# A change to a kernel

A Trainium2 kernel in raw Bass. Each change is traced through the code before it is run; then its result is given, and at the end why.

## The inputs

The reference program's inputs, by name, type and shape:

~~~text
x: float32 [1, 128, 256]
ctx_1024: float32 [1, 12544, 256]
mask_SxS2_ik0: int32 [128, 12544]
mask_BxSxS2_ff0: float32 [1, 128, 12544]
L0_xattn_W: float32 [256, 512]
L0_xattn_b: float32 [256]
L0_attn_ln_g: float32 [256]
L0_attn_ln_b: float32 [256]
L0_attn_W_qkv: float32 [256, 768]
L0_attn_b_qkv: float32 [768]
L0_attn_W_gate: float32 [256, 256]
L0_attn_b_gate: float32 [256]
L0_attn_W_proj: float32 [256, 256]
L0_attn_b_proj: float32 [256]
L0_ffn_Wg: float32 [8, 256]
L0_ffn_W1: float32 [8, 704, 256]
L0_ffn_W2: float32 [8, 704, 256]
L0_ffn_W3: float32 [8, 256, 704]
L1_xattn_w_sim: float32 [768]
L1_xattn_b_sim: float32 [1]
L1_xattn_W_qv: float32 [1024, 256]
L1_xattn_b_qv: float32 [256]
L1_attn_Wk: float32 [256, 256]
L1_attn_Wq: float32 [256, 256]
L1_attn_Wv: float32 [256, 256]
L1_attn_Wu: float32 [256, 256]
L1_attn_kln_w: float32 [16]
L1_attn_kln_b: float32 [16]
L1_attn_qln_w: float32 [16]
L1_attn_qln_b: float32 [16]
L1_ffn_ln_gamma: float32 [256]
L1_ffn_ln_beta: float32 [256]
L1_ffn_fc1_q: int32 [256, 1024]
L1_ffn_fc1_scales: float32 [2, 1024]
L1_ffn_fc1_bias: float32 [1024]
L1_ffn_fc2_q: int32 [1024, 256]
L1_ffn_fc2_scales: float32 [8, 256]
L1_ffn_fc2_bias: float32 [256]
L2_xattn_Wq: float32 [256, 256]
L2_xattn_bq: float32 [256]
L2_xattn_Wk: float32 [256, 256]
L2_xattn_bk: float32 [256]
L2_xattn_Wv: float32 [256, 256]
L2_xattn_bv: float32 [256]
L2_xattn_Wo: float32 [256, 256]
L2_xattn_bo: float32 [256]
L2_attn_Wq: float32 [256, 256]
L2_attn_Wk: float32 [256, 256]
L2_attn_Wv: float32 [256, 256]
L2_attn_Wo: float32 [256, 256]
L2_ffn_gate_w: float32 [8, 256]
L2_ffn_expert_bias: float32 [8]
L2_ffn_w_up: float32 [8, 1024, 256]
L2_ffn_w_down: float32 [8, 256, 1024]
L3_xattn_Wq: float32 [256, 256]
L3_xattn_Wk: float32 [256, 256]
L3_xattn_Wv: float32 [256, 256]
L3_xattn_Wo: float32 [256, 256]
L3_attn_q: float32 [256]
L3_attn_k: float32 [256]
L3_attn_log_decay: float32 [16]
L3_attn_norm_weight: float32 [256]
L3_attn_o_w: float32 [256, 256]
L3_ffn_gate_w: float32 [8, 256]
L3_ffn_wi_gate: float32 [8, 1024, 256]
L3_ffn_wi_up: float32 [8, 1024, 256]
L3_ffn_wo: float32 [8, 256, 1024]
~~~

## The kernel

This version passes the check below. Parts that the changes do not touch are left out, as marked.

~~~python
from contextlib import ExitStack
import numpy as np
import concourse.bass as bass
import concourse.mybir as mybir
F32 = mybir.dt.float32
F32R = mybir.dt.float32r
I32 = mybir.dt.int32
ALU = mybir.AluOpType
ACT = mybir.ActivationFunctionType
X = mybir.AxisListType.X
P = 128
D = 256
KD = D // P
H = 16
DH = D // H
HH = H // KD
NP = H // 2
NK = 12544
TK = 128
HC = 896
CH = 2 * HC
NC = NK // CH
TC = CH // TK
TH = HC // TK
BANK = 512
E = 8
BIG = 3.0e38
MASKED = 1.0e30
CAPACITY = int(P / E * 1.25)
SLOTS = P // 2
assert 2 * CAPACITY <= SLOTS
LAYERS = ["L0x", "L0a", "L0f", "L1x", "L1a", "L1f", "L2x", "L2a", "L2f", "L3x", "L3a", "L3f"]
# ... lines 33 to 38 left out
PACKS = {
    "L0x": dict(w1=512, w2=512, b=256),
# ... lines 41 to 47 left out
    "L2f": dict(gate=16, bias=8),
# ... lines 49 to 54 left out
NORM2 = {"dve": ["var2", "x2", "x2T"], "pool": ["rstd2"], "pe": ["x2T_ps"], "act": []}
TAIL = {"dve": ["o", "oT"], "pool": [], "pe": ["oT_ps", "out"], "act": []}
def stage_lists(layers):
    lists = {e: [] for e in ("pe", "dve", "act", "pool")}
    def add(layer, **stages):
        for e, names in stages.items():
            lists[e] += [f"{layer}.{n}" for n in names]
    for layer in layers:
        add(layer, **(NORM if layer != "L3a" else {"dve": ["var", "xn"], "pool": ["rstd"]}))
        if layer == "L0x":
            add(layer, dve=["mean"], pe=["out"])
        elif layer == "L0a":
            add(layer, **NORM2)
            add(layer, pe=["gate_ps", "qkv_ps", "qkT_ps", *[f"A{b}" for b in range(4)], "num_ps"],
                dve=["g", "qk", "qblk", *[f"AT{b}" for b in range(4)]], act=["sig"])
            add(layer, **TAIL)
        elif layer == "L2a":
            add(layer, pe=["qkv_ps", "qkT_ps", *[f"A{b}" for b in range(4)], "num_ps"],
                dve=["neg", "qk", "qblk", *[f"AT{b}" for b in range(4)]], act=["elu"])
            add(layer, **TAIL)
        elif layer == "L1a":
            add(layer, pe=["qkv_ps", "qkT_ps", *[f"{n}{b}" for n in ("S", "turned") for b in range(4)], "num_ps"],
                dve=["var2", "qk", "kblk", *[f"sm{b}" for b in range(4)]],
                act=["std2", "p0", "p1", "pT0", "p2", "pT1", "p3", "pT2", "pT3"])
            add(layer, **TAIL)
            add(layer, dve=["w"])
        elif layer == "L3a":
# ... lines 82 to 89 stand in the diff
                act=["y0", "y1", "yT1"])
        elif layer in ("L2x", "L3x"):
            add(layer, pe=["q_ps", "qT_ps"], dve=["q", "q4"])
            if layer == "L3x":
                add(layer, dve=["abs", "onep", "ln", "decays"], act=["e", "ln1p", "decay"])
            add(layer, **TAIL)
        elif layer == "L0f":
            add(layer, pe=["logit"], dve=["weights"])
        elif layer == "L2f":
            add(layer, pe=["logit"], dve=["logit", "weights", "var3"], act=["prob"], pool=["rstd3"])
# ... lines 100 to 102 left out
        add(layer, dve=["end"])
    return lists
TB = CH // P
PAIRS = NC * NP
KEY_UNITS = CH // (HC // 2)
# ... lines 108 to 113 left out
KEPT = {"L2x": [0 if c == 1 else 7 if c in WHOLE else 2 for c in range(7)], "L3x": [0] * 7}
# ... lines 115 to 135 left out
        self.at = {u: i for i, u in enumerate(self.units)}
# ... lines 137 to 150 left out
HELD = [(c, b) for c in range(NC) for b in range(KEPT["L2x"][c])]
# ... lines 152 to 154 left out
HELD_AT = 4480
# ... lines 156 to 160 left out
def build(nc, a, layers=LAYERS):
    ctx = ExitStack()
    with ctx:
# ... lines 164 to 167 left out
        S4 = ctx.enter_context(nc.psum_tensor("S4", [P, 4, BANK], F32))
        T2 = ctx.enter_context(nc.psum_tensor("T2", [P, 2, BANK], F32))
        O2 = ctx.enter_context(nc.psum_tensor("O2", [P, 2, BANK], F32))
        S4f = S4[:, :, :].rearrange("p b n -> p (b n)")
# ... lines 172 to 175 left out
        x2T = sb("x2T", [P, KD, P])
# ... lines 177 to 182 left out
        arena = sb("arena", [P, NK])
        ctx_in = sb("ctx_in", [P, 2, KD, HC])
        sc = sb("sc", [P, 3, CH])
        pT_at = nc.sbuf_base
        pT2 = sb("pT", [P, 2 * CH])
        pT = pT2[:, 0:4 * BANK].rearrange("p (b n) -> p b n", b=4)
# ... lines 189 to 194 left out
        work = sb("work", [P, 1536])
# ... lines 196 to 199 left out
        at = KD * CH + 2 * TB * D
# ... lines 201 to 223 left out
        def expert_cols(layer, e, part):
# ... lines 225 to 227 left out
            at = e % n * (size if n == 3 else 3 * KD * 1024)
# ... lines 229 to 243 left out
        at = 0
# ... lines 245 to 249 left out
        def pk(layer, name, k=None):
            at = 0
# ... lines 252 to 255 left out
            piece = packs[LAYERS.index(layer) % 2][:, at:at + w]
            return piece.rearrange("p (k n) -> p k n", k=k) if k else piece
        def half_in(q):
            return ctx_in[:, q] if q < 2 else sc[:, q - 2, :].rearrange("p (k n) -> p k n", k=KD)
# ... lines 260 to 268 left out
        maxes, sums, row, row_max = take(14), take(14), take(1), take(1)
        gmax, bat, rec, prob = take(1), take(1), take(1), take(8)
        rank, both = take(8), take(16)
# ... lines 272 to 274 left out
        oc = work[:, 0:256]
        acc = work[:, 256:512]
# ... lines 277 to 281 left out
        def done(e, ins, name):
            assert STAGES[e][counted[e]] == name, (e, name, STAGES[e][counted[e]])
            counted[e] += 1
            ins.then_inc(stages[e], 1)
        def need(eng, e, name):
            eng.wait_ge(stages[e], STAGES[e].index(name) + 1)
# ... lines 288 to 292 left out
        owned = {"dve": 0, "act": 0}
        def packed(eng, layer):
            eng.wait_ge(pack_in[LAYERS.index(layer) % 2], 16 * (layers.index(layer) // 2 + 1))
        L = {}
        def sems(layer, *names):
            L[layer] = {n: sem(f"{layer}_{n}") for n in names}
        for layer in layers:
            if layer == "L0x":
                sems(layer, "first_in0", "first_in1", "first_in2", "second_in0", "second_in1", "second_in2",
# ... lines 302 to 308 stand in the diff
                     "keys_in10", "keys_in11", "s_ready", "s_taken", "p_ready", "t_ready", "t_dve", "t_act", "pv_done", "o_taken",
                     "delta", "alpha", "acc_taken", "finished", "early_in", "early_ready", "early_taken",
                     "held_in")
            elif layer == "L1f":
                sems(layer, "q_in")
            elif layer == "L3f":
                sems(layer, *[f"{n}_in{b}" for n in ("up", "down") for b in range(4)], "g_ready", "act_done", "h_ready",
                     "t_ready", "t_dve", "t_act", "y_ready", "y_taken")
            elif layer in FF:
                sems(layer, *[f"{n}_in{b}" for n in ("up", "down") for b in range(HELD_BUFFERS[layer])], "g_ready",
                     "act_done", "h_ready", "t_act", "y_ready", "y_taken")
        held_a = arena[:, HELD_AT:HELD_AT + IN_ARENA * 2 * D].rearrange("p (u n) -> p u n", n=2 * D)
        held_b = mask_bias[:, KD * D:KD * D + IN_MASK * 2 * D].rearrange("p (u n) -> p u n", n=2 * D)
        held_c = wide[:, 12288:12288 + IN_WIDE * 2 * D].rearrange("p (u n) -> p u n", n=2 * D)
        def held(of):
            n = HELD.index(of)
# ... lines 325 to 330 left out
        held_out = nc.dram_tensor("held_values", (P, len(HELD) * 2 * D), F32, kind="Internal").ap()
        held_out = held_out.rearrange("p (u n) -> p u n", n=2 * D)
        block = ctx.enter_context(nc.Block())
        @block.sync
        def _(sp):
# ... lines 336 to 342 left out
            def load_early_weights(of, s):
                at = sum(PACKS[of][n] for n in ("wq", "wk"))
                sp.dma_start(mask_bias[:, 0:KD * D], a[f"pack_{of}"][:, at:at + KD * D]).then_inc(s, 16)
# ... lines 346 to 348 left out
            if layers[0] != "L0x":
# ... lines 350 to 373 left out
            def dump_held(n):
# ... lines 375 to 378 left out
                for u in HELD[n * DUMPED:(n + 1) * DUMPED]:
                    sp.dma_start(held_out[:, HELD.index(u)], held(u)).then_inc(s["held_out"], 16)
            def load_early(of):
# ... lines 382 to 384 left out
                if of == "L3x":
                    sp.wait_ge(L["L2x"]["s_taken"], 4 * PAIRS)
                    load_early_weights(of, s["early_in"])
            for i, layer in enumerate(layers):
# ... lines 389 to 404 left out
                elif layer == "L1x":
                    s = L[layer]
                    def load_half(n, q):
                        if q < 2:
                            load_ctx(s[f"ctx_in{q}"], n, q)
                        else:
                            sp.dma_start(half_in(q), a["ctx_cols"][bass.ds(n, 1)].rearrange(
                                "a p k n -> p (a k) n")).then_inc(s[f"ctx_in{q}"], 16)
# ... lines 413 to 418 left out
                    with sp.Fori(1, NC // 2) as n:
                        for q in range(4):
                            sp.wait_ge(s["s_ready"], 4 * n + (q - 3))
                            load_half(4 * n + q, q)
                    for q in range(2):
                        sp.wait_ge(s["s_ready"], 2 * NC - 5 + q)
# ... lines 425 to 428 left out
                    for n in range(2 * NC):
                        if n >= 4:
                            sp.wait_ge(s["pv_ready"], n - 3)
                        load_nat(n)
                    sp.wait_ge(s["s_ready"], 2 * NC)
                    load_early("L2x")
                elif layer in ("L2x", "L3x"):
# ... lines 436 to 446 left out
                    def load_held(c):
                        n, units = HELD.index((c, 0)), plan.kept[c]
                        sp.wait_ge(L["L0x"]["held_out"], 16 * len(HELD))
                        if c >= 2:
                            sp.wait_ge(s["pv_done"], NP * (c - 1))
                        sp.dma_start(vv[:, c % 2, 0:2 * units, :].rearrange("p (u t) d -> p u (t d)", t=2),
                                     held_out[:, n:n + units]).then_inc(s["held_in"], 16)
# ... lines 454 to 457 left out
                    def load_keys(c, hf, half):
                        sp.wait_ge(s["t_dve"], plan.emptied(("K", c, hf, 2 * half + 1)))
                        if c:
                            sp.wait_ge(s["s_ready"], 2 * (NP * (c - 1) + NP // 2 * (hf + 1) - 1) + half + 1)
# ... lines 462 to 465 left out
                    def load_next_ctx(c, half):
                        if c + 1 >= NC:
                            return
                        sp.wait_ge(s["t_ready"], plan.at["K", c, 1, 2 * half + 1] + 1)
# ... lines 470 to 482 left out
                    if layer == "L2x":
                        sp.wait_ge(s["t_ready"], plan.at["K", NC - 1, 1, KEY_UNITS - 1] + 1)
                        load_early("L3x")
                    else:
                        need(sp, "pe", f"{layer}.q_ps")
                        sp.dma_start(packs[1][:, 0:sum(PACKS["L3f"].values())], a["pack_L3f"]).then_inc(pack_in[1], 16)
                        sp.wait_ge(s["s_ready"], 2 * (NP * (NC - 1) + NP // 2))
                        load_expert(0)
                        sp.wait_ge(s["s_ready"], 2 * PAIRS)
# ... lines 492 to 553 left out
        def _(pe):
            mm = nc.tensor.matmul
            def transposes(out, src, n, w=P):
                for t in range(n):
                    last = nc.tensor.transpose(out[0:w, t * P:(t + 1) * P], src[:, t * w:(t + 1) * w], ident)
                return last
            def product(out, lhsT, rhs, n=KD):
                for k in range(n):
                    last = mm(out, lhsT[:, k, :], rhs[:, k, :], start=(k == 0), stop=(k == n - 1))
                return last
            def warm(bank, n):
                for _ in range(n):
                    mm(bank[:, 0:P], ident, ident, start=True, stop=True)
            def early(of, b, bank, free=0):
# ... lines 568 to 572 left out
                for t in (2 * b, 2 * b + 1):
                    half, at = divmod(t, TB // 2)
# ... lines 575 to 578 left out
            def after(n, bank, free=0):
# ... lines 580 to 586 left out
                for t in (2 * b, 2 * b + 1):
                    part, at = divmod(t, TB // 2)
# ... lines 589 to 626 left out
            def tail(layer, wait):
# ... lines 628 to 633 left out
                else:
                    warm(S4[:, 0], wait)
# ... lines 636 to 643 left out
            def qkv(layer, src, wait):
# ... lines 645 to 647 left out
                elif layer == "L0a":
                    pe.wait_ge(L["L0x"]["after_taken"], 3)
# ... lines 650 to 660 left out
                warm(S4[:, 2], wait)
# ... lines 662 to 667 left out
            def cross(layer):
# ... lines 669 to 675 left out
                def key_unit(c, hf, nb):
                    u = ("K", c, hf, nb)
                    pe.wait_ge(s[f"ctx_in{nb // 2}"], 16 * (c + 1))
# ... lines 679 to 683 left out
                    last.then_inc(s["t_ready"], 1)
                def value_unit(c, b):
                    u = ("V", c, b)
                    pe.wait_ge(s[f"ctx_in{(2 * b + 1) // (TB // 2)}"], 16 * (c + 1))
                    bank_free(u)
                    for t in (2 * b, 2 * b + 1):
                        half, at = divmod(t, TB // 2)
# ... lines 691 to 693 left out
                    last.then_inc(s["t_ready"], 1)
                def scores(m, half):
# ... lines 696 to 698 left out
                    if m or half:
                        pe.wait_ge(s["s_taken"], 4 * m + 2 * half)
# ... lines 701 to 705 left out
                    last.then_inc(s["s_ready"], 1)
                def turn(m, g):
                    u = ("T", m, g)
                    if g == 0:
                        pe.wait_ge(s["p_ready"], 2 * m + 1)
                    if 4 * g < TB <= 4 * g + 3:
                        pe.wait_ge(s["p_ready"], 2 * m + 2)
                    bank_free(u)
                    for t in range(4):
                        i, b = divmod(4 * g + t, TB)
                        last = nc.tensor.transpose(ring(plan, u)[:, t * P:(t + 1) * P],
                                                   weights_of(2 * m + i)[:, b * P:(b + 1) * P], ident)
                    last.then_inc(s["t_ready"], 1)
                def multiply(m):
                    c, j = divmod(m, NP)
                    if j == 0:
                        if c == EARLY:
                            pe.wait_ge(s["early_taken"], VALUE_UNITS)
                        else:
                            if plan.kept[c]:
                                pe.wait_ge(s["held_in"], 16 * sum(1 for k in plan.kept[0:c + 1] if k))
                            if plan.kept[c] < VALUE_UNITS:
                                pe.wait_ge(s["t_act"], plan.emptied(("V", c, VALUE_UNITS - 1)))
                    if m % 2 == 0 and m:
                        pe.wait_ge(s["o_taken"], m // 2)
                    pe.wait_ge(s["t_dve"], plan.emptied(("T", m, 4)))
                    pe.wait_ge(s["t_act"], plan.emptied(("T", m, TURNS - 1)))
                    for t in range(2 * TB):
                        i, b = divmod(t, TB)
                        g = t % 4
                        at = (2 * (m % 2) + i) * P
                        last = mm(O2[32 * g:32 * g + 32, 1, at:at + P], vv[:, c % 2, b, j * 32:(j + 1) * 32],
                                  pT2[:, t * P:(t + 1) * P], start=(b < 4), stop=(b >= TB - 4))
                    last.then_inc(s["pv_done"], 1)
                def turn_quad(quad):
# ... lines 741 to 743 left out
                    transposes(ring(plan, u), o_sb, 4).then_inc(s["t_ready"], 1)
# ... lines 745 to 779 left out
            def dispatched(layer):
# ... lines 781 to 791 left out
                def up(p):
                    for j in range(2):
                        for i in range(2):
                            pe.wait_ge(s[f"up_in{(2 * p + i) % 4}"], 16 * (p // 2 + 1))
                        for n in range(2):
                            for k in range(KD):
                                for i in range(2):
                                    w = expert_up((2 * p + i) % 4).rearrange("p (j k n) -> p j k n", j=2, k=KD)
                                    at = (2 * p + i) * SLOTS
# ... lines 801 to 803 left out
                def turn(p):
                    pe.wait_ge(s["h_ready"], p + 1)
                    for j in range(2):
                        transposes(T2[:, j], hid[:, j * BANK:(j + 1) * BANK], 4).then_inc(s["t_ready"], 1)
                def down(p):
                    for i in range(2):
                        pe.wait_ge(s[f"down_in{(2 * p + i) % 4}"], 16 * (p // 2 + 1))
                    pe.wait_ge(s["t_dve"], p + 1)
                    pe.wait_ge(s["t_act"], p + 1)
# ... lines 813 to 836 left out
            def gated_dense(layer):
# ... lines 838 to 861 left out
                if layer == "L0f":
                    pe.wait_ge(L["L0x"]["after_taken"], len(AFTER))
# ... lines 864 to 868 left out
            def dense(layer):
# ... lines 870 to 879 left out
                def down(e):
# ... lines 881 to 883 left out
                    pe.wait_ge(s["t_act"], e + 1)
                    if e >= 2:
                        pe.wait_ge(s["y_taken"], e - 1)
                    product(O2[:, b, 0:D], hidden(b), w, E).then_inc(s["y_ready"], 1)
# ... lines 888 to 893 left out
            for layer in layers:
                norm(layer)
                packed(pe, layer)
                if layer == "L0x":
# ... lines 898 to 904 left out
                    for u, (c, b) in enumerate(PASSING):
                        first = bufs[c % 3].rearrange("p (h k n) -> p h k n", h=2, k=KD)[:, 0]
# ... lines 907 to 929 left out
                if layer in ("L0a", "L2a"):
# ... lines 931 to 933 left out
                    else:
                        after(6, T2[:, 1], 4)
                        after(7, O2[:, 1], 5)
                        pe.wait_ge(L["L0x"]["after_taken"], 6)
# ... lines 938 to 941 left out
                    else:
                        pe.wait_ge(L["L0x"]["after_taken"], 8)
# ... lines 944 to 950 left out
                elif layer == "L1a":
# ... lines 952 to 965 left out
                    for h in range(12, H):
                        last = mm(O2[:, 1, h * DH:(h + 1) * DH], matsT3[:, h, :], vaug[:, h, 0:DH],
# ... lines 968 to 970 left out
                elif layer == "L3a":
                    warm(S4[:, 0], 13)
                    need(pe, "dve", f"{layer}.V")
                    for h in range(H):
                        last = mm(O2[:, 1, h * DH:(h + 1) * DH], decays[:, h, :], vaug[:, h, 0:DH],
# ... lines 976 to 978 left out
                elif layer == "L1f":
                    norm2(layer)
                    need(pe, "dve", f"{layer}.x2T")
# ... lines 982 to 984 left out
                    for i in range(2):
                        done("pe", product(S4[:, i], x2T, w1[:, :, i * BANK:(i + 1) * BANK]), f"{layer}.z_ps{i}")
                    pe.wait_ge(L["L2x"]["early_taken"], VALUE_UNITS)
                    for i in range(2):
                        warm(T2[:, 0], 8 * i)
                        need(pe, "act", f"{layer}.y{i}")
                        done("pe", transposes(S4[:, 2 + i], hid[:, i * BANK:(i + 1) * BANK], 4), f"{layer}.yT_ps{i}")
                    for t in range(8):
                        if t % 4 == 0:
                            need(pe, "act" if t else "dve", f"{layer}.yT{t // 4}")
                        last = mm(O2[:, 0, 0:D], hidT[:, t, :], w2[:, t, :], start=(t == 0), stop=(t == 7))
# ... lines 996 to 998 left out
                elif layer in FF:
                    need(pe, "dve", f"{layer}.xT")
                    if layer == "L2f":
                        pe.wait_ge(L["L3x"]["early_taken"], VALUE_UNITS)
                    done("pe", product(O2[:, 0, 0:E], xT, pk(layer, "gate", KD)), f"{layer}.logit")
                    (dispatched if layer == "L3f" else dense if layer == "L2f" else gated_dense)(layer)
                elif layer == "L1x":
                    s = L[layer]
                    warm(O2[:, 1], 9)
# ... lines 1008 to 1062 stand in the diff
                    fT = arena[:, 1024:1024 + 768].rearrange("p (k n) -> p k n", k=6)
                    for k in range(8):
                        last = mm(O2[:, 1, 0:D], xT[:, k, :] if k < 2 else fT[:, k - 2, :], w[:, k, :],
                                  start=(k == 0), stop=(k == 7))
                    done("pe", last, f"{layer}.out")
        @block.scalar
        def _(act):
            def cross(layer):
                s = L[layer]
                plan = PLANS[layer]
                bias = pk(layer, "bk") if layer == "L2x" else None
                def key_unit(c, hf, nb):
                    u = ("K", c, hf, nb)
                    act.wait_ge(s["t_ready"], plan.at[u] + 1)
# ... lines 1077 to 1080 left out
                    dst = keys_hl[:, 0, nb * (HC // 2):(nb + 1) * (HC // 2)]
                    src = ring(plan, u)[:, 0:HC // 2]
                    if bias is None:
                        ins = nc.scalar.activation(dst, src, ACT.Copy)
                    else:
                        ins = nc.scalar.activation(dst, src, ACT.Identity, bias=bias[:, hf:hf + 1])
                    ins.then_inc(s["up_taken"], 1)
                def value_unit(c, b):
                    u = ("V", c, b)
                    act.wait_ge(s["t_ready"], plan.at[u] + 1)
                    if c >= 2:
                        act.wait_ge(s["pv_done"], NP * (c - 1))
                    nc.scalar.activation(vv[:, c % 2, 2 * b:2 * b + 2, :].rearrange("p t n -> p (t n)"), ring(plan, u),
                                         ACT.Copy).then_inc(s["t_act"], 1)
                def take_turned(m, g):
                    u = ("T", m, g)
                    act.wait_ge(s["t_ready"], plan.at[u] + 1)
                    if m:
                        act.wait_ge(s["pv_done"], m)
                    nc.scalar.activation(pT2[:, g * BANK:(g + 1) * BANK], ring(plan, u), ACT.Copy).then_inc(s["t_act"], 1)
                def take_quad(quad):
                    act.wait_ge(s["pv_done"], 2 * (quad + 1))
                    if quad:
                        act.wait_ge(s["t_ready"], plan.at["O", quad - 1] + 1)
                    nc.scalar.activation(o_sb[:, :], O2[:, 1, :], ACT.Copy).then_inc(s["o_taken"], 1)
                def soften(n):
                    c, h = divmod(n, H)
                    act.wait_ge(s["s_taken"], 4 * (n // 2) + 3 + n % 2)
                    nc.scalar.activation(weights_of(n), weights_of(n), ACT.Exp, bias=n_best[c % 2][:, h:h + 1],
                                         scale=-1.0, accum_out=l_new[c % 2][:, h:h + 1]).then_inc(s["p_ready"], 1)
# ... lines 1111 to 1133 left out
                for m in range(PAIRS):
# ... lines 1135 to 1148 left out
                    if m % NP == NP - 2:
                        act.wait_ge(s["delta"], m // NP + 1)
                        nc.scalar.activation(alpha, alpha, ACT.Exp).then_inc(s["alpha"], 1)
# ... lines 1152 to 1154 left out
            def dispatched(layer):
# ... lines 1156 to 1158 left out
                for p in range(E // 2):
# ... lines 1160 to 1165 left out
                    act.wait_ge(s["t_ready"], 2 * p + 2)
                    nc.scalar.activation(hidT[:, 4:8, :].rearrange("p t n -> p (t n)"), T2[:, 1], ACT.Copy) \
                        .then_inc(s["t_act"], 1)
# ... lines 1169 to 1178 left out
            def dense(layer):
                s = L[layer]
                for e in range(E):
# ... lines 1182 to 1185 left out
                    nc.scalar.activation(arena[:, b * 1024:(b + 1) * 1024].rearrange("p (i n) -> p i n", i=2),
                                         S4[:, 2 * b:2 * b + 2], ACT.Gelu).then_inc(s["t_act"], 1)
            def take_early(of, b, bank):
                s = L[of]
                act.wait_ge(s["early_ready"], b + 1)
                nc.scalar.activation(vv[:, EARLY % 2, 2 * b:2 * b + 2, :].rearrange("p t n -> p (t n)"), bank,
                                     ACT.Copy).then_inc(s["early_taken"], 1)
            def take_after(n, bank):
                act.wait_ge(L["L0x"]["after_ready"], n + 1)
                nc.scalar.activation(held(AFTER[n]), bank, ACT.Copy).then_inc(L["L0x"]["after_taken"], 1)
            for layer in layers:
                if layer == "L0x":
# ... lines 1198 to 1200 left out
                    for c in range(NC):
                        act.wait_ge(s[f"second_in{c % 3}"], 16 * (c // 3 + 1))
                        half = bufs[c % 3].rearrange("p (h k n) -> p h k n", h=2, k=KD)[:, 1]
                        for k in range(KD):
                            nc.scalar.activation(half[:, k], half[:, k], ACT.Copy,
                                                 accum_out=parts4[:, c, 1, k:k + 1]).then_inc(s["second_summed"], 1)
# ... lines 1207 to 1219 left out
                elif layer == "L2a":
# ... lines 1221 to 1223 left out
                    done("act", nc.scalar.activation(work[:, 512:1024], work[:, 512:1024], ACT.Exp), f"{layer}.elu")
# ... lines 1225 to 1228 left out
                elif layer == "L1a":
                    for b, bank in enumerate((T2[:, 1], O2[:, 0], O2[:, 1])):
# ... lines 1231 to 1234 left out
                    def soft(b):
                        need(act, "dve", f"{layer}.sm{b}")
                        piece = mats[:, b * BANK:(b + 1) * BANK]
                        done("act", nc.scalar.activation(piece, piece, ACT.Exp), f"{layer}.p{b}")
                    def take_turned(b):
                        need(act, "pe", f"{layer}.turned{b}")
                        done("act", nc.scalar.activation(matsT[:, b * BANK:(b + 1) * BANK], S4[:, b], ACT.Copy),
                             f"{layer}.pT{b}")
# ... lines 1243 to 1247 left out
                elif layer == "L1f":
                    for b, bank in ((4, T2[:, 1]), (5, O2[:, 1]), (6, S4[:, 3])):
                        take_early("L2x", b, bank)
                    for i in range(2):
                        half_hid = hid[:, i * BANK:(i + 1) * BANK]
# ... lines 1253 to 1255 left out
                    done("act", nc.scalar.activation(hidT[:, 4:8, :].rearrange("p t n -> p (t n)"), S4[:, 3], ACT.Copy),
                         f"{layer}.yT1")
                elif layer in ("L2x", "L3x"):
                    cross(layer)
                elif layer in FF:
                    if layer == "L2f":
                        take_early("L3x", 6, T2[:, 1])
                    if layer != "L0f":
                        need(act, "dve", f"{layer}.logit")
                        done("act", nc.scalar.activation(prob, prob, ACT.Exp, accum_out=row), f"{layer}.prob")
# ... lines 1266 to 1286 stand in the diff
            def link(ins):
                owned["dve"] += 1
                ins.then_inc(own["dve"], 1)
                dve.wait_ge(own["dve"], owned["dve"])
            def bcast(ap, n, inner=True):
                m = ap.shape[1]
                if inner:
                    return ap.unsqueeze(2).to_broadcast([P, m, n])
                return ap.unsqueeze(1).to_broadcast([P, n, m])
            def variance(src, layer, stage):
                link(V.bn_stats(stats, src))
                link(V.bn_aggr(mv, stats))
                done("dve", V.tensor_scalar(mv[:, 1:2], mv[:, 1:2], 1e-5, None, ALU.add), f"{layer}.{stage}")
            def scaled(out, src):
                return V.tensor_scalar(out, src, mv[:, 0:1], rstd, ALU.subtract, ALU.mult)
# ... lines 1302 to 1310 left out
            def norm2(layer):
# ... lines 1312 to 1318 left out
                done("dve", V.tensor_copy(x2T[:, :, :].rearrange("p k n -> p (k n)"), T2[:, 1, 0:D]), f"{layer}.x2T")
            def unpack_weights(b):
                return link(V.scalar_tensor_tensor(fb[:, b, 0:2048], fb[:, b, 0:2048].bitcast(I32), 128.0,
                                                   fb[:, b, 2048:4096], ALU.subtract, ALU.mult))
# ... lines 1323 to 1346 left out
                link(V.tensor_tensor(eye_a, eye_a, C["before"], ALU.mult))
# ... lines 1348 to 1361 left out
            def dispatched(layer):
# ... lines 1363 to 1383 left out
                for p in range(E // 2):
# ... lines 1385 to 1390 left out
                    dve.wait_ge(s["t_ready"], 2 * p + 1)
                    V.tensor_copy(hidT[:, 0:4, :].rearrange("p t n -> p (t n)"), T2[:, 0]).then_inc(s["t_dve"], 1)
                take_slots(E // 2 - 1)
                dve.wait_ge(s["y_ready"], E // 2 + 1)
            def gated_dense(layer):
                s = L[layer]
                def add_up(e):
                    dve.wait_ge(s["y_ready"], e + 1)
                    V.scalar_tensor_tensor(yacc, O2[:, e % 2, 0:D], wts[:, e:e + 1], yacc, ALU.mult, ALU.add) \
                        .then_inc(s["y_taken"], 1)
                    dve.wait_ge(s["y_taken"], e + 1)
# ... lines 1402 to 1420 left out
            def cross(layer):
# ... lines 1422 to 1424 left out
                def key_unit(c, hf, nb):
# ... lines 1426 to 1428 left out
                    src = ring(plan, u)[:, 0:HC // 2]
                    if layer == "L2x":
                        ins = V.scalar_tensor_tensor(low, src, pk(layer, "bk")[:, hf:hf + 1], up.bitcast(F32),
                                                     ALU.add, ALU.subtract)
                    else:
                        ins = V.tensor_tensor(low, src, up.bitcast(F32), ALU.subtract)
                    ins.then_inc(s["t_dve"], 1)
                def take_turned(m, g):
                    u = ("T", m, g)
                    dve.wait_ge(s["t_ready"], plan.at[u] + 1)
                    if m:
                        dve.wait_ge(s["pv_done"], m)
                    V.tensor_copy(pT2[:, g * BANK:(g + 1) * BANK], ring(plan, u)).then_inc(s["t_dve"], 1)
                def take_quad(quad):
                    u = ("O", quad)
                    dve.wait_ge(s["t_ready"], plan.at[u] + 1)
                    h = quad % 4
                    src = ring(plan, u).rearrange("p (a b g m d) -> p a b m d g", a=2, b=2, g=4, m=2)
# ... lines 1447 to 1449 left out
                    last.then_inc(s["t_dve"], 1)
                def take_mask(c):
                    dve.wait_ge(s["mask_in"], 16 * c + 16)
                    if layer == "L2x":
                        ins = V.tensor_scalar(mask_bias[:, :], mask_in.bitcast(I32), 0.0, MASKED, ALU.is_equal, ALU.mult)
                    else:
                        ins = V.tensor_scalar(mask_bias[:, :], mask_in, 1.0e9, None, ALU.mult)
                    ins.then_inc(s["mask_taken"], 1)
                    dve.wait_ge(s["mask_taken"], c + 1)
                def take_scores(n, i):
                    c, h = divmod(n, H)
                    m = n // 2
                    dve.wait_ge(s["s_ready"], 2 * m + i + 1)
                    if i:
                        dve.wait_ge(s["s_taken"], 4 * m + n % 2 + 1)
                    elif m >= 2:
                        dve.wait_ge(s["t_ready"], plan.at["T", m - 2, TURNS - 1] + 1)
                    before, after = (n_half, n_best[c % 2]) if i else (n_best[1 - c % 2], n_half)
                    V.tensor_tensor_reduce(
                        weights_of(n)[:, i * HC:(i + 1) * HC], S4f[:, n % 2 * 2 * BANK:n % 2 * 2 * BANK + HC],
                        mask_bias[:, i * HC:(i + 1) * HC], 1.0, before[:, h:h + 1],
                        ALU.add, ALU.min, after[:, h:h + 1]).then_inc(s["s_taken"], 1)
                def sum_up(c):
                    dve.wait_ge(s["p_ready"], H * (c + 1))
# ... lines 1474 to 1477 left out
                def add_up(c):
                    acc3 = acc.rearrange("p (h d) -> p h d", h=H)
                    V.tensor_tensor(acc3, acc3, bcast(alpha, DH), ALU.mult).then_inc(s["acc_taken"], 1)
                    dve.wait_ge(s["acc_taken"], c + 1)
                    dve.wait_ge(s["t_dve"], plan.emptied(("O", 4 * c + 3)))
                    V.tensor_tensor(acc, acc, oc, ALU.add).then_inc(s["finished"], 1)
                    dve.wait_ge(s["finished"], 3 * c + 3)
# ... lines 1485 to 1529 left out
                for m in range(PAIRS):
# ... lines 1531 to 1544 left out
                    if j == NP - 2:
                        dve.wait_ge(s["s_taken"], 4 * (m + 2))
                        V.tensor_tensor(alpha, n_best[c % 2], n_best[1 - c % 2], ALU.subtract).then_inc(s["delta"], 1)
# ... lines 1548 to 1558 left out
                ins = V.tensor_tensor(x2[:, :].rearrange("p (h d) -> p h d", h=H),
                                      acc.rearrange("p (h d) -> p h d", h=H), bcast(l_sum, DH), ALU.mult)
                if layer == "L2x":
                    link(ins)
                    ins = V.tensor_tensor(x2[:, :], x2[:, :], pk(layer, "bv"), ALU.add)
# ... lines 1564 to 1567 left out
            for layer in layers:
# ... lines 1569 to 1571 left out
                if layer == "L0x":
# ... lines 1573 to 1580 left out
                    for c in range(NC):
                        dve.wait_ge(s[f"first_in{c % 3}"], 16 * (c // 3 + 1))
                        V.tensor_reduce(parts4[:, c, 0], bufs[c % 3].rearrange("p (h k n) -> p h k n", h=2, k=KD)[:, 0],
                                        X, ALU.add).then_inc(s["first_summed"], 1)
# ... lines 1585 to 1712 left out
                elif layer in FF:
# ... lines 1714 to 1720 left out
                    elif layer == "L2f":
                        softmax_gate(layer, pk(layer, "bias"))
# ... lines 1723 to 1725 left out
                        link(V.tensor_reduce(row, wts, X, ALU.add))
                        link(V.tensor_scalar(row, row, 1e-6, None, ALU.add))
                        link(V.reciprocal(row, row))
                        done("dve", V.tensor_scalar(wts, wts, row, None, ALU.mult), f"{layer}.weights")
                    else:
# ... lines 1731 to 1737 left out
                        link(V.tensor_reduce(row, wts, X, ALU.add))
                        link(V.reciprocal(row, row))
                        link(V.tensor_scalar(prob, prob, row, None, ALU.mult))
# ... lines 1741 to 1748 left out
                        need(dve, "pool", f"{layer}.rstd3")
                        link(scaled(yacc, yacc))
                    residual(layer, None, yacc)
                elif layer == "L1x":
                    s = L[layer]
                    w = pk(layer, "w_sim")
                    link(V.tensor_tensor(x2[:, :], xn[:, :], w[:, 0:D], ALU.mult))
                    link(V.tensor_reduce(row, x2[:, :], X, ALU.add))
                    link(V.tensor_tensor(row, row, pk(layer, "b_sim"), ALU.add))
                    link(V.tensor_tensor(x2[:, :], xn[:, :], w[:, 2 * D:3 * D], ALU.mult))
# ... lines 1759 to 1796 stand in the diff
                    need(dve, "pe", f"{layer}.fT_ps")
                    done("dve", V.tensor_copy(arena[:, 1024:1024 + 768], S4f[:, 0:768]), f"{layer}.fT")
                    residual(layer, "out", O2[:, 1, 0:D])
def blocks(w):
    k = w.shape[0] // P
    return w.reshape(k, P, w.shape[1]).transpose(1, 0, 2).reshape(P, k * w.shape[1])
def rows(*vs):
    return [np.broadcast_to(np.reshape(v, (1, -1)), (P, np.size(v))) for v in vs]
def pack(*parts):
    return np.ascontiguousarray(np.concatenate(parts, axis=1))
# ... lines 1807 to 1815 left out
def layout(i):
    c = i["ctx_1024"][0]
    L0W = i["L0_xattn_W"]
    turned = np.arange(D).reshape(KD, NP // 2, 2, DH).transpose(0, 2, 3, 1).ravel()
    out = {
        "x": i["x"][0],
        "consts": constants(),
        "ctx_cols": c.reshape(2 * NC, HC, KD, P).transpose(0, 3, 2, 1),
        "ctx_rows": c.reshape(2 * NC, TH, TK, D).transpose(0, 2, 1, 3).reshape(2 * NC, TK, TH * D),
        "mask_L2x": i["mask_SxS2_ik0"].reshape(P, NC, CH).transpose(1, 0, 2),
        "mask_L3x": i["mask_BxSxS2_ff0"][0].reshape(P, NC, CH).transpose(1, 0, 2),
        "fc1_q": blocks(i["L1_ffn_fc1_q"]),
        "fc2_q": blocks(i["L1_ffn_fc2_q"]),
        "fc1_scales": pack(*rows(i["L1_ffn_fc1_scales"])),
        "fc2_scales": pack(*rows(i["L1_ffn_fc2_scales"])),
        "pack_L0x": pack(blocks(L0W[:, :D].T), blocks(L0W[:, D:].T), *rows(i["L0_xattn_b"])),
        "pack_L0a": pack(blocks(i["L0_attn_W_qkv"]), blocks(i["L0_attn_W_gate"]), blocks(i["L0_attn_W_proj"]),
                         *rows(i["L0_attn_ln_g"], i["L0_attn_ln_b"], i["L0_attn_b_qkv"], i["L0_attn_b_gate"],
                               i["L0_attn_b_proj"])),
        "pack_L0f": pack(blocks(i["L0_ffn_Wg"].T)),
        "pack_L1x": pack(blocks(i["L1_xattn_W_qv"]),
# ... lines 1837 to 1856 left out
    for layer, names in ups.items():
# ... lines 1858 to 1879 left out
~~~

## The check

Each version is built for the chip and then run in the instruction-level simulator with its race detector on. The run must end, and the outputs must be finite and agree with the reference within bounds. A version can fail by a data race, a semaphore race, a deadlock, NaN or inf, wrong values, a read of memory that it has not written, or a refusal by the build. The simulator fills memory that was never written with NaN and refuses most reads of bytes that still belong to an earlier tile. The race detector takes semaphore waits and drains, with what follows from them, as order. Queue order serves between TensorE's matmuls and transposes, except in the row-tile case below; on another engine it does not order a compute instruction's write after an earlier compute instruction's read, whatever the distance. It also counts as data races, when nothing orders them, two engines on one PSUM bank and 32-partition quadrant, reads included; two matmuls from different row tiles of one tiling mode into one bank and quadrant; and two Pool instructions in which different Q7 cores both read or both write the same 16 partitions, the cores being counted from each operand's start partition. A wait on an engine's compute instruction covers its earlier compute instructions. Most reads of SBUF or PSUM bytes last written under another tensor's name are refused, padding included.

## Change 1, to the kernel above

~~~diff
--- before.py
+++ after.py
@@ -82,8 +82,8 @@
             add(layer, pe=["num_ps"], dve=["V", "var2"], pool=["rstd2"])
             add(layer, **TAIL)
         elif layer == "L1x":
-            add(layer, dve=["A", "AT", "max", "gmax", "bat", "f", "fT"], pe=["AT_ps", "hc_ps", "fT_ps", "out"],
-                pool=["gmax"], act=["bat"])
+            add(layer, dve=["A", "AT", "fold", "m", "max", "gmax", "bat", "total", "f", "fT"],
+                pe=["AT_ps", "fold_ps", "m_ps", "hc_ps", "total_ps", "fT_ps", "out"], pool=["gmax"], act=["bat"])
         elif layer == "L1f":
             add(layer, **NORM2)
             add(layer, pe=["z_ps0", "z_ps1", "yT_ps0", "yT_ps1", "out"], dve=["z0", "z1", "yT0"],
@@ -302,7 +302,7 @@
                      "first_summed", "second_summed", "wv_in", "held_ready", "held_taken", "held_out",
                      "after_ready", "after_taken")
             elif layer == "L1x":
-                sems(layer, "ctx_in0", "ctx_in1", "ctx_in2", "ctx_in3", "s_ready", "s_taken", "p_ready", "nat_in0", "nat_in1", "nat_in2", "nat_in3", "t_ready", "t_dve", "t_act",
+                sems(layer, "ctx_in0", "ctx_in1", "ctx_in2", "ctx_in3", "s_ready", "s_taken", "p_ready", "nat_in0", "nat_in1", "nat_in2", "nat_in3", "moved", "lowered", "t_ready", "t_dve", "t_act",
                      "pv_ready")
             elif layer in ("L2x", "L3x"):
                 sems(layer, "ctx_in0", "ctx_in1", "mask_in", "mask_taken", "up_taken", "keys_in00", "keys_in01",
@@ -1008,55 +1008,52 @@
                     need(pe, "dve", f"{layer}.A")
                     done("pe", transposes(T2[:, 1], x2, KD), f"{layer}.AT_ps")
                     need(pe, "dve", f"{layer}.AT")
-                    def sim(n, q, first=False):
-                        pe.wait_ge(s[f"ctx_in{q}"], 16 * n + 16)
-                        if q >= 2 or not first:
-                            pe.wait_ge(s["s_taken"], 4 * n + (q - 1))
-                        for n0, n1 in ((0, BANK), (BANK, HC)):
-                            for k in range(KD):
-                                last = mm(S4f[:, q % 2 * 2 * BANK + n0:q % 2 * 2 * BANK + n1], x2T[:, k, :],
-                                          half_in(q)[:, k, n0:n1], start=(k == 0), stop=(k == KD - 1))
+                    def sim(n):
+                        q = n % 4
+                        pe.wait_ge(s[f"ctx_in{q}"], 16 * (n // 4 + 1))
+                        if n >= 2:
+                            pe.wait_ge(s["s_taken"], n - 1)
+                            pe.wait_ge(s["moved"], n - 1)
+                        for t in range(TH):
+                            last = product(S4f[:, n % 2 * 2 * BANK + t * P:n % 2 * 2 * BANK + (t + 1) * P],
+                                           half_in(q)[:, :, t * P:(t + 1) * P], x2T)
                         last.then_inc(s["s_ready"], 1)
-                    for q in range(4):
-                        sim(0, q, True)
-                    with pe.Fori(1, NC // 2) as n:
-                        for q in range(4):
-                            sim(n, q)
-                    for q in range(2):
-                        sim(NC // 2, q)
-                    def turn(n):
-                        pe.wait_ge(s["p_ready"], n + 1)
-                        if n:
-                            pe.wait_ge(s["t_dve"], n)
-                            pe.wait_ge(s["t_act"], n)
-                        for g, blocks in ((0, 4), (1, TH - 4)):
-                            transposes(T2[:, g], sc[:, n % 2, 4 * g * TK:(4 * g + blocks) * TK], blocks) \
-                                .then_inc(s["t_ready"], 1)
+                    for n in range(2 * NC):
+                        sim(n)
+                    warm(O2[:, 1], 16)
+                    need(pe, "dve", f"{layer}.fold")
+                    done("pe", transposes(T2[:, 0], work[:, 0:P], 1), f"{layer}.fold_ps")
+                    need(pe, "dve", f"{layer}.m")
+                    done("pe", transposes(T2[:, 1], work[:, 256:256 + P], 1), f"{layer}.m_ps")
                     def multiply(n):
                         pe.wait_ge(s[f"nat_in{n % 4}"], 16 * (n // 4 + 1))
                         for t in range(TH):
-                            if t in (0, 4):
-                                pe.wait_ge(s["t_act" if t else "t_dve"], n + 1)
-                            last = mm(O2[:, 0, 0:D], pT[:, 2 * (n % 2) + t // 4, t % 4 * P:(t % 4 + 1) * P],
+                            if t == 0:
+                                pe.wait_ge(s["p_ready"], n + 2 if n else 1)
+                            elif n == 0 and t == 4:
+                                pe.wait_ge(s["p_ready"], 2)
+                            last = mm(O2[:, 0, 0:D], arena[:, n * HC + t * P:n * HC + (t + 1) * P],
                                       wide[:, (n % 4) * HC * KD + t * D:(n % 4) * HC * KD + (t + 1) * D],
                                       start=(n == 0 and t == 0), stop=(n == 2 * NC - 1 and t == TH - 1))
                         last.then_inc(s["pv_ready"], 1)
-                    warm(T2[:, 1], 20)
-                    turn(0)
-                    for n in range(1, 2 * NC):
-                        turn(n)
-                        multiply(n - 1)
+                    warm(O2[:, 1], 10)
+                    for n in range(2 * NC):
+                        multiply(n)
                         if n == 2:
                             need(pe, "dve", f"{layer}.bat")
-                            done("pe", mm(O2[:, 1, 0:D + 1], sc[:, 2, 0:P], work[:, 512:512 + D + 1], start=True, stop=True),
+                            done("pe", mm(O2[:, 1, 0:D + 1], sc[:, 2, HC:HC + P], work[:, 512:512 + D + 1], start=True, stop=True),
                                  f"{layer}.hc_ps")
-                    multiply(2 * NC - 1)
+                    need(pe, "dve", f"{layer}.total")
+                    for t in range(TH):
+                        last = mm(S4[:, 2, 0:1], sc[:, 2, t * P:(t + 1) * P], work[:, 512 + D:512 + D + 1],
+                                  start=(t == 0), stop=(t == TH - 1))
+                    done("pe", last, f"{layer}.total_ps")
                     warm(T2[:, 0], 3)
                     need(pe, "dve", f"{layer}.f")
                     warm(T2[:, 0], 6)
                     need(pe, "dve", f"{layer}.f")
-                    transposes(S4[:, 0], arena[:, 0:512], 4)
-                    done("pe", transposes(S4[:, 1], arena[:, 512:768], 2), f"{layer}.fT_ps")
+                    transposes(S4[:, 0], sc[:, 0, 0:512], 4)
+                    done("pe", transposes(S4[:, 1], sc[:, 0, 512:768], 2), f"{layer}.fT_ps")
                     warm(T2[:, 0], 3)
                     need(pe, "dve", f"{layer}.fT")
                     w = pk(layer, "w_qv", 8)
@@ -1266,21 +1263,22 @@
                     (dispatched if layer == "L3f" else dense if layer == "L2f" else gated_dense)(layer)
                 elif layer == "L1x":
                     s = L[layer]
-                    need(act, "dve", f"{layer}.max")
                     for n in range(2 * NC):
-                        if n >= 2:
-                            act.wait_ge(s["t_ready"], 2 * (n - 1))
-                        nc.scalar.activation(sc[:, n % 2, 0:HC], arena[:, n * HC:(n + 1) * HC], ACT.Exp, bias=rec,
-                                             accum_out=sums[:, n:n + 1]).then_inc(s["p_ready"], 1)
-                        if n == 0:
+                        if n == HELD_AT // HC:
+                            act.wait_ge(L["L0x"]["held_out"], 16 * len(HELD))
+                        act.wait_ge(s["s_ready"], n + 1)
+                        nc.scalar.activation(arena[:, n * HC:(n + 1) * HC], S4f[:, n % 2 * 2 * BANK:n % 2 * 2 * BANK + HC],
+                                             ACT.Copy).then_inc(s["moved"], 1)
+                    for n in range(2 * NC):
+                        at = n * HC
+                        for i, (n0, n1) in enumerate(((0, 4 * P), (4 * P, HC)) if n == 0 else ((0, HC),)):
+                            act.wait_ge(s["lowered"], n + 2 if n else i + 1)
+                            nc.scalar.activation(arena[:, at + n0:at + n1], arena[:, at + n0:at + n1], ACT.Exp) \
+                                .then_inc(s["p_ready"], 1)
+                        if n == 1:
                             need(act, "dve", f"{layer}.gmax")
                             done("act", nc.scalar.activation(bat, row_max, ACT.Exp, bias=gmax, scale=1.0),
                                  f"{layer}.bat")
-                        act.wait_ge(s["t_ready"], 2 * n + 2)
-                        if n >= 2:
-                            act.wait_ge(s["pv_ready"], n - 1)
-                        nc.scalar.activation(pT[:, 2 * (n % 2) + 1, 0:(TH - 4) * P], T2[:, 1, 0:(TH - 4) * P], ACT.Copy) \
-                            .then_inc(s["t_act"], 1)
         @block.vector
         def _(dve):
             V = nc.vector
@@ -1759,38 +1757,65 @@
                     done("dve", V.tensor_tensor(x2[:, :], x2[:, :], w[:, D:2 * D], ALU.add), f"{layer}.A")
                     need(dve, "pe", f"{layer}.AT_ps")
                     done("dve", V.tensor_copy(x2T[:, :, :].rearrange("p k n -> p (k n)"), T2[:, 1, 0:D]), f"{layer}.AT")
-                    dve.wait_ge(L["L0x"]["held_out"], 16 * len(HELD))
-                    with dve.Fori(0, NC) as c:
-                        for i in range(2):
-                            dve.wait_ge(s["s_ready"], 2 * c + (i + 1))
-                            V.tensor_scalar(arena[:, bass.ds(c * CH + i * HC, HC)],
-                                            S4f[:, i * 2 * BANK:i * 2 * BANK + HC], row, None, ALU.add, ALU.max,
-                                            accum_out=maxes[:, bass.ds(2 * c + i, 1)]).then_inc(s["s_taken"], 1)
+                    folded = sc[:, 2, 0:HC]
+                    fold, fold_last = work[:, 0:P], work[:, P:2 * P]
+                    for n in range(2 * NC):
+                        dve.wait_ge(s["s_ready"], n + 1)
+                        src = S4f[:, n % 2 * 2 * BANK:n % 2 * 2 * BANK + HC]
+                        if n:
+                            dve.wait_ge(s["s_taken"], n)
+                        if n == 0:
+                            V.tensor_copy(folded, src).then_inc(s["s_taken"], 1)
+                        elif n < 2 * NC - 1:
+                            V.tensor_tensor(folded, src, folded, ALU.max).then_inc(s["s_taken"], 1)
+                        else:
+                            link(V.tensor_reduce(fold, folded.rearrange("p (t n) -> p n t", n=P), X, ALU.max))
+                            V.tensor_reduce(fold_last, src.rearrange("p (t n) -> p n t", n=P), X, ALU.max) \
+                                .then_inc(s["s_taken"], 1)
                     dve.wait_ge(s["s_taken"], 2 * NC)
-                    link(V.tensor_reduce(row_max, maxes, X, ALU.max))
-                    done("dve", V.tensor_scalar(rec, row_max, -1.0, None, ALU.mult), f"{layer}.max")
+                    done("dve", V.tensor_tensor(fold, fold, fold_last, ALU.max), f"{layer}.fold")
+                    need(dve, "pe", f"{layer}.fold_ps")
+                    link(V.tensor_reduce(row_max, T2[:, 0, 0:P], X, ALU.max))
+                    done("dve", V.tensor_copy(work[:, 256:256 + P], row_max.to_broadcast([P, P])), f"{layer}.m")
+                    need(dve, "dve", f"{layer}.m")
+                    done("dve", V.tensor_tensor(row_max, row_max, row, ALU.add), f"{layer}.max")
+                    def lower(n):
+                        at = n * HC
+                        dve.wait_ge(s["moved"], n + 1)
+                        for n0, n1 in ((0, 4 * P), (4 * P, HC)) if n == 0 else ((0, HC),):
+                            piece = arena[:, at + n0:at + n1].rearrange("p (t n) -> p t n", n=P)
+                            V.tensor_tensor(piece, piece, bcast(T2[:, 1, 0:P], (n1 - n0) // P, False), ALU.subtract) \
+                                .then_inc(s["lowered"], 1)
+                    def add_up(n):
+                        dve.wait_ge(s["p_ready"], n + 2)
+                        other = arena[:, 0:HC] if n == 1 else folded
+                        ins = V.tensor_tensor(folded, other, arena[:, n * HC:(n + 1) * HC], ALU.add)
+                        if n == 2 * NC - 1:
+                            done("dve", ins, f"{layer}.total")
+                        else:
+                            link(ins)
+                    f = [sc[:, 0, k * D:(k + 1) * D] for k in range(3)]
+                    need(dve, "pe", f"{layer}.m_ps")
+                    lower(0)
+                    lower(1)
                     need(dve, "pool", f"{layer}.gmax")
                     done("dve", V.tensor_scalar(gmax, gmax, -1.0, None, ALU.mult), f"{layer}.gmax")
-                    f = [arena[:, k * D:(k + 1) * D] for k in range(3)]
-                    def turned(n):
-                        dve.wait_ge(s["t_ready"], 2 * n + 1)
-                        if n >= 2:
-                            dve.wait_ge(s["pv_ready"], n - 1)
-                        V.tensor_copy(pT[:, 2 * (n % 2), :], T2[:, 0]).then_inc(s["t_dve"], 1)
                     V.tensor_copy(work[:, 512:512 + D], xn[:, :])
                     V.memset(work[:, 512 + D:512 + D + 1], 1.0)
+                    lower(2)
                     need(dve, "act", f"{layer}.bat")
-                    done("dve", V.tensor_copy(sc[:, 2, 0:P], bat.to_broadcast([P, P])), f"{layer}.bat")
-                    for n in range(2 * NC):
-                        turned(n)
-                        if n == 3:
+                    done("dve", V.tensor_copy(sc[:, 2, HC:HC + P], bat.to_broadcast([P, P])), f"{layer}.bat")
+                    for n in range(1, 2 * NC):
+                        if n + 2 < 2 * NC:
+                            lower(n + 2)
+                        add_up(n)
+                        if n == 4:
                             need(dve, "pe", f"{layer}.hc_ps")
                             link(V.reciprocal(wts[:, 0:1], O2[:, 1, D:D + 1]))
                             link(V.tensor_scalar(f[2], O2[:, 1, 0:D], wts[:, 0:1], None, ALU.mult))
                             link(V.tensor_tensor(f[2], f[2], xn[:, :], ALU.mult))
-                    dve.wait_ge(s["p_ready"], 2 * NC)
-                    link(V.tensor_reduce(rec, sums, X, ALU.add))
-                    link(V.reciprocal(rec, rec))
+                    need(dve, "pe", f"{layer}.total_ps")
+                    link(V.reciprocal(rec, S4[:, 2, 0:1]))
                     dve.wait_ge(s["pv_ready"], 2 * NC)
                     link(V.tensor_scalar(f[0], O2[:, 0, 0:D], rec, None, ALU.mult))
                     done("dve", V.tensor_tensor(f[1], xn[:, :], f[0], ALU.mult), f"{layer}.f")
~~~

### Trace

1. Hunks in order.
   - Stage lists: L1x gains `fold`, `m`, `total` on DVE and `fold_ps`, `m_ps`, `total_ps` on PE.
   - Semaphores: `moved` and `lowered` are added.
   - PE: `sim(n)` is turned round (keys on partitions) and writes S4 banks 0-1 or 2-3. `turn` is gone. `fold_ps` goes to T2 bank 0 and `m_ps` to T2 bank 1. `multiply` reads arena. `total_ps` goes to S4 bank 2, and `fT` is made from `sc[:, 0]`.
   - ACT: one loop copies S4 to arena with `moved`, and a second takes Exp in place with `p_ready`.
   - DVE: a running maximum from S4 into `sc[:, 2, 0:HC]` with `s_taken`, then fold, `lower` and `add_up`, with `f` in `sc[:, 0]`.

2. Stage order against `done`. DVE calls run A, AT, fold, m, max, gmax, bat, total, f, fT, which is the list. PE runs AT_ps, fold_ps, m_ps, hc_ps, total_ps, fT_ps, out, also the list. The assertion in `done` holds for them.

3. Shapes in `sim`. The lhsT is `half_in(q)[:, k, t*P:(t+1)*P]`, 128 by 128, and the rhs is `x2T[:, k, :]`, 128 columns. For n=0, t=0..6 fill columns 0 to 895: t=0..3 in bank 0, t=4..6 in bank 1. For n=1 the base is 1024, so banks 2 and 3. No product crosses a bank. `start` clears the whole bank's bits per t, but every earlier group in that bank has finished accumulating, so its data stays.

4. Reuse of S4 by PE. At n=2, PE waits `s_taken` >= 1 and `moved` >= 1, which are the DVE and ACT reads of n=0. At n=13 it waits for 12 of each, covering n=11. PE's writes are ordered after both readers.

5. Are the two readers ordered with each other? ACT runs `act.wait_ge(s["s_ready"], n + 1)` and then the Copy from `S4f[:, n % 2 * 2 * BANK:n % 2 * 2 * BANK + HC]`, incrementing `moved`. DVE runs `dve.wait_ge(s["s_ready"], n + 1)`, then `if n: dve.wait_ge(s["s_taken"], n)`, and reads the same slice.
   - n=0: both are released by `s_ready` = 1. DVE does `V.tensor_copy(folded, src)` from banks 0-1, and ACT copies banks 0-1. DVE waits on no `moved`; ACT waits on no `s_taken`.
   - n=6: DVE waits `s_ready` >= 7 and its own `s_taken` >= 6. ACT waits `s_ready` >= 7. PE's n=6 needed both counts at 5, so it orders only the reads up to n=4. The two n=6 reads of banks 0-1 stay unordered.
   - n=13: DVE's `fold_last` reduction and ACT's copy of banks 2-3 stand the same way.
   
   Could an ACT wait supply the order? The only other ACT wait in the loop is `held_out` at n=5, which concerns DMAs. On DVE the first wait on `moved` is in `lower(0)`, after all 14 maxima. Nothing orders the pair.

6. Does a read beside a read matter? The Trainium skill's PSUM page says that ScalarE and VectorE on one bank and quadrant at once raise `PSUM_COLLISION`, read against read included, with wrong data for the readers. The check counts this as a data race. All 128 partitions are read on both sides, so every quadrant is shared. For contrast, the `key_unit` of cross has DVE take `up`, the result of ACT's read of the same bank, as an operand; here DVE takes nothing from ACT's copy before reading.

7. Could something earlier stop it: arena ownership? ACT now writes arena. `HELD_AT // HC` = 4480 / 896 = 5, so columns from 4480 on wait for `held_out`; columns 0 to 4479 are written without that wait and lie below the held region. Earlier DVE work is ordered through PE's `need(pe, "dve", f"{layer}.AT")` and `s_ready`. No fault appears in printed lines.

8. Semaphore counts downstream. `lowered` gets 2 for n=0, then 1 each: after n it is n+2, which ACT awaits. `p_ready` likewise; `multiply(0)` waits 1 and then 2, and `multiply(n)` waits n+2. `add_up(1)` waits 3, which covers chunks 0 and 1. Sync's waits use `s_ready` up to 14, still reached, and `pv_ready` still reaches 14.

9. Deadlock? `lower(0)`, `lower(1)`, then gmax, `lower(2)` and the DVE wait for act `bat`. ACT does Exp 0, Exp 1 and then waits for `gmax`, which DVE gives before needing bat. PE's `hc_ps` comes after `multiply(2)`, needing `p_ready` 4, that is `lower(2)`, issued before the bat wait. DVE waits for `hc_ps` at n=4. No cycle.

10. Other banks. T2 bank 1 holds `m_ps` while DVE's `lower` reads it; PE meanwhile warms O2 bank 1 and multiplies into O2 bank 0. At n=4 DVE reads O2 bank 1 after `hc_ps`, with PE in O2 bank 0. `total_ps` in S4 bank 2 follows `total`, after all S4 readers. `fT_ps` follows `f`. These close.

11. Operands. `V.tensor_tensor(folded, src, folded, ALU.max)` has one PSUM input, and `lower` has only T2 in PSUM. `sc[:, 2, HC:HC + P]` ends at 1024 of 1792. `f` ends at column 768 of `sc[:, 0]`, whose last context read is `sim(10)`, ordered by `s_ready` reaching 14. The `fold` transposes read columns written before `done` of fold. Nothing there refuses the build.

12. Weighing. The ACT and DVE reads of the same S4 banks are unordered from n=0 on, on every schedule, because each is gated only by `s_ready` and its own engine's progress. No earlier refusal or hang was found. The forecast is a PSUM bank conflict reported as a data race between ACT's Copy into arena and DVE's running maximum.

Verdict before the run: it fails with a data race (chance of passing: 4 in 100).

### Result

The version failed with a data race.

~~~text
PsumBankConflict: PSUM bank conflict (core 0): Activation READ(S4) and the earlier DVE READ(S4) both use PSUM bank 0, partitions 0-31, and nothing orders them: the earlier instruction is DVE instruction #117 and engine Activation is only synchronized with DVE instructions through #116.
Prior Instruction I-15754 : DVE TensorCopy wait:S[L1x_s_ready]>=1 out=[dt.float32@sc_set+3584:[[5376, 128], [1, 896]]] in=[dt.float32@S4_set:[[2048, 128], [1, 896]]]  update:S[L1x_s_taken]++1
Current Instruction I-12555 : ACT Activation wait:S[L1x_s_ready]>=1 out=[dt.float32@arena_set:[[12544, 128], [1, 896]]] in=[dt.float32@S4_set:[[2048, 128], [1, 896]], 0, 1, 0] func=ActivationFunctionType.Copy  update:S[L1x_moved]++1
~~~

## Trying a fix

Step 5 of the trace found this fault. DVE #117 is the n=0 `V.tensor_copy(folded, src)` and the Activation is the n=0 Copy that increments `moved`; both wait only for `L1x_s_ready` >= 1 and read S4 bank 0. A repair can order each pair of reads.

~~~diff
--- before.py
+++ after.py
@@ -1268,4 +1268,5 @@
                             act.wait_ge(L["L0x"]["held_out"], 16 * len(HELD))
                         act.wait_ge(s["s_ready"], n + 1)
+                        act.wait_ge(s["s_taken"], n + 1)
                         nc.scalar.activation(arena[:, n * HC:(n + 1) * HC], S4f[:, n % 2 * 2 * BANK:n % 2 * 2 * BANK + HC],
                                              ACT.Copy).then_inc(s["moved"], 1)
~~~

ACT's copy n now follows DVE's read n. DVE's read n+1 uses the other bank pair, and its read n+2 follows `sim(n + 2)`, which waits for `moved` >= n+1. DVE waits for `moved` inside its loop only through PE, and only for the copies of earlier chunks, so no cycle arises, and its own waits order the increments of `s_taken`. At n=13 the count reaches 14. The remaining risk is a second fault in arena, `work` or `sc`, whose other users are partly left out. Chance of passing: 80 in 100.

The patched version passed the check.

The run confirms that ACT's wait for `s_taken` >= n + 1 closes the reported pair, and that no second fault showed under the check; the patched version was not run on a chip. The patch cures the fault and keeps the whole change. It gives up the overlap of the two reads of one chunk. PE's own `pe.wait_ge(s["s_taken"], n - 1)` is now implied by its wait for `moved`. The printed lines show no second place to mend.

## Why change 1 failed

The deciding rule, in the check and on the Trainium skill's PSUM page, is that two engines on one bank and quadrant, when nothing orders them, can collide even when both only read. That page reports wrong data for most colliding readers, so a result on a chip is at risk if the two reads overlap. Before the change DVE alone read these scores from S4 in this phase, and ACT took them from arena.

The trace in hindsight. The forecast was right, and for the real cause: steps 5 and 6 decided it. Recounted, the numbers hold: the 14 calls of `sim` bring `s_ready` to 14, PE at n=13 waits for `moved` >= 12, `lowered` reaches n+2 after chunk n, and `sim(10)` is the last context read of `sc[:, 0]`. Step 6's contrast with `key_unit` in cross rests on left-out lines, since the definition of `up` and its wait are not printed. Step 7's view of the held region also rests partly on lines left out. The first result stops at this pair and does not test the later counts; the patched version, which leaves the downstream code as it was, builds, ends and agrees with the reference under the check.

To carry over. When a second engine is added as a reader of a PSUM tile, look for an order between the two reads wherever they share a bank and quadrant, by a wait of one reader on the other or by a chain of waits; a shared producer semaphore, and a producer that waits for both, do not by themselves order the two reads of one chunk.
